# A change to a kernel

A Trainium2 kernel in raw Bass. Each change is traced through the code before it is run; then its result is given, and at the end why.

## The inputs

From the reference program:

~~~python
kernel_name = 'mk_adaln_d1_jaxref_r8_fc0b66'
~~~

The reference program's inputs, by name, type and shape:

~~~text
L0_attn_x: float32 [8, 1024, 128]
L0_attn_ln1_w: float32 [128]
L0_attn_ln1_b: float32 [128]
L0_attn_q_w: float32 [64, 128]
L0_attn_q_b: float32 [64]
L0_attn_k_w: float32 [64, 128]
L0_attn_k_b: float32 [64]
L0_attn_v_w: float32 [128, 128]
L0_attn_v_b: float32 [128]
L0_attn_o_w: float32 [128, 128]
L0_attn_o_b: float32 [128]
L0_attn_ln2_w: float32 [128]
L0_attn_ln2_b: float32 [128]
L0_attn_f1_w: float32 [512, 128]
L0_attn_f1_b: float32 [512]
L0_attn_f2_w: float32 [128, 512]
L0_attn_f2_b: float32 [128]
L0_ffn_gate_w: float32 [16, 128]
L0_ffn_gate_bias: float32 [16]
L0_ffn_w1: float32 [16, 64, 128]
L0_ffn_w2: float32 [16, 128, 64]
L0_ffn_w3: float32 [16, 64, 128]
L0_ffn_ws1: float32 [64, 128]
L0_ffn_ws2: float32 [128, 64]
L0_ffn_ws3: float32 [64, 128]
L0_c: float32 [8, 128]
L0_wmod: float32 [128, 768]
~~~

## The kernel

This version passes the check below. Parts that the changes do not touch are left out, as marked.

~~~python
from contextlib import ExitStack
import concourse.bass as bass
from concourse import mybir
F32 = mybir.dt.float32
F32R = mybir.dt.float32r
BF16 = mybir.dt.bfloat16
ALU = mybir.AluOpType
ACT = mybir.ActivationFunctionType
AX = mybir.AxisListType
P = 128
D = 128
F = 64
NSEQ = 8
STEPS = 8
TILES = 4
W = TILES * P
E = 16
NG = 4
UNITS = 8
ALLU = UNITS + 1
FC = 4
LN_EPS = 1e-5
ATTN_EPS = 1e-6
MASKED = -1e30
SENTINEL = -2e30
CHOSEN = 2e30
MLP_SLOT = 6
GA, SB, CB, GB = range(4)
ROW_SA, ROW_CA, ROW_GA = range(3)
def layer_kernel(nc, a):
    x_v = a["x"].rearrange("(q s t p) d -> q s p t d", q=2, s=STEPS, t=TILES)
    out_v = a["out"].rearrange("(q s t p) d -> q s p t d", q=2, s=STEPS, t=TILES)
    with ExitStack() as ctx:
        def sb(name, shape, dt=F32):
            return ctx.enter_context(nc.sbuf_tensor(name, shape, dt))
        def ps(name, shape):
            return ctx.enter_context(nc.psum_tensor(name, shape, F32))
        def sem(name):
            return ctx.enter_context(nc.semaphore(name))
# ... lines 40 to 46 left out
        f1b = sb("f1b", [P, FC])
        cT = sb("cT", [P, NSEQ])
        silu_c = sb("silu_c", [P, NSEQ])
        ob_row = sb("ob_row", [P, D])
        gb_row = sb("gb_row", [P, E])
# ... lines 52 to 54 left out
        gate_w = sb("gate_w", [P, E])
        modr = sb("modr", [P, 3, NSEQ, D])
        modc = sb("modc", [P, 4, NSEQ])
        gaf2b = sb("gaf2b", [P, NSEQ])
        bq = sb("bq", [P, 2])
        vb_row = sb("vb_row", [P, D])
# ... lines 61 to 91 left out
        x1 = sb("x1", [P, 2, TILES, D])
        un = sb("un", [P, 2, TILES, D])
        u2T_h = sb("u2T_h", [P, 2, W], F32R)
        u2T_l = sb("u2T_l", [P, 2, W], F32R)
# ... lines 96 to 100 left out
        X = sb("X", [P, 2, TILES, D])
# ... lines 102 to 136 left out
        psP = ps("psP", [P, 2, W])
        banks = [psA[:, :], psB[:, :], psC[:, :], psY[:, :], psR[:, 0, :], psR[:, 1, :], psP[:, 0, :], psP[:, 1, :]]
        GLO_POOL = (3, 5)
        def wait_glo(eng, s, i):
            mine = [k for k in range(2 * FC) if (k in GLO_POOL) == (i in GLO_POOL)]
            eng.wait_ge(g_lo_pool if i in GLO_POOL else g_lo_dve, len(mine) * s + mine.index(i) + 1)
        def yT_of(q):
            return psY[:, :] if q else psP[:, 1, :]
        scores, nums, kv = psP[:, :, 0:P], psR[:, :, 0:D + 1], psR[:, 0, D + 4:2 * D + 5]
        small_in, attn_in, moe_in = sem("small_in"), sem("attn_in"), sem("moe_in")
        s_silu, s_cb, s_modr_ps, s_modr_cp, s_modc_ps, s_setup = (
            sem(n) for n in ("c_silu", "c_spread", "modr_ps", "modr_copied", "modc_ps", "setup_step"))
        s_fold_ps, s_wvo, s_vb_ps, s_modr, s_weights, s_pool0 = (
            sem(n) for n in ("fold_ps", "wvo_ready", "vbias_ps", "modr_ready", "weights_ready", "pool_consts"))
        xa_in = [sem("xa_in0"), sem("xa_in1")]
# ... lines 152 to 165 left out
        S = {n: sem(n) for n in names}
# ... lines 167 to 172 left out
        ROUTE = 13
        def iterations(eng, iteration):
            iteration(None, 0, 1, 2)
            with eng.Fori(1, STEPS - 2) as t:
                iteration(t - 1, t, t + 1, t + 2)
            iteration(STEPS - 3, STEPS - 2, STEPS - 1, None)
            iteration(STEPS - 2, STEPS - 1, None, None)
            iteration(STEPS - 1, None, None, None)
        wait_value = {e.engine: e.alloc_register("wait_value") for e in (nc.sync, nc.tensor, nc.vector)}
        def stand_alone(eng, semaphore, value):
            if not isinstance(value, int):
                eng.reg_mov(wait_value[eng.engine], value)
                value = wait_value[eng.engine]
            eng.wait_ge(small_in, 16 * len(SMALL))
            eng.wait_ge(semaphore, value)
        row_order = sorted(range(NSEQ), key=lambda b: b % (NSEQ // 2))
        def seq(s, q):
            return s // 2 + NSEQ // 2 * q
        def wide(row, n=TILES):
            return row.unsqueeze(1).to_broadcast([P, n, row.shape[-1]])
        raw_w1, raw_w3, raw_w2 = X, Xo, h2T
        raw_f1, raw_f2 = g, gu
# ... lines 195 to 202 left out
        cspread = x1
        flat = lambda t3: t3[:, :, :, :].rearrange("p a b c -> p (a b c)")
        SMALL = [(cT[:, :], "cT"), (flat(wmod)[:, 0:6 * D], "wmod"), (vecs[:, :], "vecs"), (f1b[:, :], "f1b")]
        ATTN = [(raw_vw, "v_w"), (raw_owT, "o_wT"), (raw_qk[:, :], "qk_wT"), (ident[:, :], "ident"),
                (causal[:, :], "causal"), (carry[:, :], "carry"), (raw_f1[:, 0, :], "f1_wT"),
                (ob_row[:, :], "o_b_row"), (gb_row[:, :], "gate_b_row")]
        MOE = [(flat(raw_w1), "w1T"), (flat(raw_w3), "w3T"), (raw_w2[:, :, :].rearrange("p a b -> p (a b)"), "w2T"),
# ... lines 210 to 214 left out
        def _(sp):
            def rows_of(view, q, s):
                return view[q, bass.ds(s, 1), :, :, :].rearrange("o p t d -> (o p) t d")
            def load_x(dst, loaded, s):
                for q in range(2):
                    sp.dma_start(dst[:, q, :, :], rows_of(x_v, q, s)).then_inc(loaded[q], 16)
            def get(places, done):
                for dst, name in places:
                    sp.dma_start(dst, a[name]).then_inc(done, 16)
            get(SMALL, small_in)
            load_x(xa, xa_in, 0)
            get(ATTN, attn_in)
            get(MOE, moe_in)
            sp.wait_ge(u_ready, 2)
# ... lines 229 to 249 left out
        def _(pe):
            def product(out, w_h, w_l, x_h, x_l, start=True, stop=True):
                pe.matmul(out, w_h, x_h, start=start, stop=False)
                pe.matmul(out, w_l, x_h, start=False, stop=False)
                return pe.matmul(out, w_h, x_l, start=False, stop=stop)
            pe.wait_ge(small_in, 16 * len(SMALL))
            pe.wait_ge(s_cb, 1)
            wm = flat(wmod)
            for b in row_order:
                pe.matmul(banks[b][:, 0:3 * D], cspread[:, b // TILES, b % TILES, :], wm[:, 0:3 * D],
                          start=True, stop=True).then_inc(s_modr_ps, 1)
            pe.wait_ge(s_modr_cp, NSEQ)
            for j in range(4):
                last = pe.matmul(psA[:, j * NSEQ:(j + 1) * NSEQ], wm[:, (2 + j) * D:(3 + j) * D], silu_c[:, :],
                                 start=True, stop=True)
            last.then_inc(s_modc_ps, 1)
            pe.wait_ge(attn_in, 16 * len(ATTN))
            pe.matmul(psB[:, 0:D], raw_vw, raw_owT, start=True, stop=True)
            for k in range(2):
# ... lines 269 to 278 left out
            def transposes(bank, src, done):
                for t in range(TILES):
                    last = pe.transpose(bank[:, t * P:(t + 1) * P], src[:, t, :], ident[:, :])
                last.then_inc(done, 1)
            def p_transpose(p, q):
                pe.wait_ge(u1_ready, 2 * p + q + 1)
                if q == 0 and not (isinstance(p, int) and p == 0):
                    pe.wait_ge(sc_ready, TILES * p)
                transposes(psP[:, q, :], u1[:, q, :, :], u1T_ps)
            def p_v(p, q):
                pe.wait_ge(u1hi, 2 * p + q + 1)
                pe.wait_ge(u1lo, 2 * p + q + 1)
                for t in range(TILES):
                    cols = slice(t * P, (t + 1) * P)
                    last = product(psP[:, q, cols], u1T_h[:, q, cols], u1T_l[:, q, cols], wv_h[:, :], wv_l[:, :])
                last.then_inc(v_ps, 1)
            def p_qk(p, k):
                pe.wait_ge(v_ready, 2 * p + k + 1)
                for q in range(2):
                    last = product(psP[:, k, :], wqk_h[:, 2 * k + q, :], wqk_l[:, 2 * k + q, :],
                                   u1T_h[:, q, :], u1T_l[:, q, :], start=(q == 0), stop=(q == 1))
                last.then_inc(k_ps if k else q_ps, 1)
            def p_kt(p):
                pe.wait_ge(q_relu, p + 1)
                pe.wait_ge(kT_ready, p + 1)
                for t in range(TILES):
                    last = pe.transpose(psP[:, 0, t * P:(t + 1) * P], kT[:, t * P:(t + 1) * P], ident[:, :])
                last.then_inc(kt_ps, 1)
            def a_scores(c, s, t):
                if t == 0:
                    pe.wait_ge(qT_ready, s + 1)
                    pe.wait_ge(kT_ready, s + 1)
                    pe.wait_ge(kt_ready, s + 1)
                    pe.wait_ge(k_relu, s + 1)
                    if c is not None:
                        pe.wait_ge(out_ready, 2 * c + 1)
                else:
                    pe.wait_ge(sc_ready, TILES * s + t)
                cols = slice(t * P, (t + 1) * P)
                for q in range(2):
                    rows = slice(F * q, F * q + F)
                    last = pe.matmul(scores[:, q, :], kT[rows, cols], qT[rows, cols], start=True, stop=True)
                last.then_inc(sc_ps, 1)
            def a_sums(s, t):
                if t == 0:
                    pe.wait_ge(v_ready, 2 * s + 2)
                    pe.wait_ge(state_ready, s + 1)
                    if not (isinstance(s, int) and s == 0):
                        pe.wait_ge(tanh_done, s)
                        pe.wait_ge(combT_ready, s)
                else:
                    pe.wait_ge(x1_ready, TILES * s + t)
                for q in range(2):
                    rows = slice(F * q, F * q + F)
                    pe.matmul(kv[rows, :], kt[:, t, rows], v1[:, q, t, :], start=True, stop=True)
                pe.wait_ge(sc_ready, TILES * s + t + 1)
                if t:
                    pe.wait_ge(state_sum, TILES * s + t)
                cols = slice(t * P, (t + 1) * P)
                for q in range(2):
                    rows = slice(F * q, F * q + F)
                    pe.matmul(nums[:, q, :], scT[:, t % 2, q, :], v1[:, q, t, :], start=True, stop=False)
                    last = pe.matmul(nums[:, q, :], qT[rows, cols], state[rows, :], start=False, stop=True)
                last.then_inc(num_ps, 1)
            def a_transpose2(s, q):
                pe.wait_ge(u2b_ready if q else u2_ready, s + 1)
                transposes(psR[:, q, :], un[:, q, :, :], u2T_ps)
            def a_f1(c, s, i):
                q, j = i // FC, i % FC
# ... lines 348 to 358 left out
            def a_f2(s, i):
                q, j = i // FC, i % FC
                pe.wait_ge(g_hi, 2 * FC * s + i + 1)
                wait_glo(pe, s, i)
                product(psR[:, q, :], f2_h[:, j, :], f2_l[:, j, :], ghi[:, i % 3, :], glo[:, i % 3, :],
                        start=(j == 0), stop=(j == FC - 1)).then_inc(f2_ps, 1)
            def a_y2T(s, q):
                pe.wait_ge(y2_ready, 2 * s + q + 1)
                for t in range(TILES):
                    last = pe.transpose(psR[:, q, t * P:(t + 1) * P], y2[:, q, t * P:(t + 1) * P], ident[:, :])
                last.then_inc(y2T_ps, 1)
            def a_transpose3(s, q):
                pe.wait_ge(u3b_ready if q else u3_ready, s + 1)
                transposes(psR[:, q, :], un[:, q, :, :], u3T_ps)
            def a_gate(s):
                pe.wait_ge(h2_ready, 2 * s + 2)
                for k in range(8):
                    last = pe.matmul(psR[:, 0, k * E:(k + 1) * E], h2T[:, k // TILES, (k % TILES) * P:(k % TILES + 1) * P],
                                     gate_w[:, :], start=True, stop=True)
                last.then_inc(gate_ps, 1)
            def a_parts(s):
                stand_alone(pe, parts_ready, s + 1)
                wb = psR[:, 1, :].bitcast(BF16)
                for k in range(8):
                    last = pe.transpose(wb[0:3 * E, k * P:(k + 1) * P], parts[:, k, :], ident_b[:, :])
                last.then_inc(parts_ps, 1)
# ... lines 385 to 406 left out
            def c_comb(c, n):
                q, uu = n // ALLU, n % ALLU
                if uu == UNITS:
                    return
                if n == 0:
                    pe.wait_ge(combT_ready, c + 1)
                if n:
                    pe.wait_ge(hid_ready, 2 * ALLU * c + n)
                pe.matmul(psC[:, :], sel[:, uu, :], combT[:, q * W:(q + 1) * W], start=True, stop=True).then_inc(comb_ps, 1)
            def c_down(c, n, s):
                q, uu = n // ALLU, n % ALLU
                pe.wait_ge(hid_hi, 2 * ALLU * c + n + 1)
                pe.wait_ge(hid_lo, 2 * ALLU * c + n + 1)
                if n == ALLU:
                    pe.wait_ge(y_ready, 2 * c + 1)
                if n == 0 and s is None:
                    pe.wait_ge(out_ready, 2 * c)
                rows = slice(0, P) if uu < UNITS else slice(F, P)
                product(psY[:, :], w2_h[rows, uu, :], w2_l[rows, uu, :], hid_h[rows, n % 3, :], hid_l[rows, n % 3, :],
                        start=(uu == 0), stop=(uu == UNITS)).then_inc(w2_ps, 1)
            def c_yT(c, q):
                pe.wait_ge(y_ready, 2 * c + q + 1)
                if q == 0:
                    pe.wait_ge(k_relu, min(c + 3, STEPS) if isinstance(c, int) else c + 3)
                for t in range(TILES):
                    last = pe.transpose(yT_of(q)[:, t * P:(t + 1) * P], y[:, t * P:(t + 1) * P], ident[:, :])
                last.then_inc(yT_ps, 1)
            pe.wait_ge(s_weights, 1)
            for q in range(2):
                p_transpose(0, q)
            for q in range(2):
                p_v(0, q)
            for k in range(2):
                p_qk(0, k)
            p_kt(0)
            a_scores(None, 0, 0)
            a_scores(None, 0, 1)
            a_sums(0, 0)
            def iteration(c, s, p, m):
                for n in range(2 * ALLU + 2):
                    mlp = n == MLP_SLOT and s is not None
                    shared = n % ALLU == UNITS
                    if mlp:
                        if c is None:
                            pe.wait_ge(s_weights, 2)
                            pe.wait_ge(moe_in, 16 * len(MOE))
                        for i in range(2 * FC + 2):
                            if i < 2 * FC:
                                a_f1(c, s, i)
                            if c is not None and i == 1:
                                c_down(c, n - 2, s)
                            if c is not None and i == 2 * FC:
                                c_up(c, n, s)
                                c_comb(c, n)
                            if i >= 2:
                                a_f2(s, i - 2)
                    if s is not None and n == 18:
                        c_up(s, 0, None)
                    if p is not None and n == (17 if c is not None else 9):
                        p_kt(p)
                    if c is not None and shared:
                        c_down(c, n - 2, s)
                    if c is not None and 1 <= n < 2 * ALLU and not mlp:
                        c_up(c, n, s)
                    if s is not None and 1 <= n < TILES - 1:
                        a_scores(None, s, n + 1)
                    if p is not None and n == 3:
                        p_transpose(p, 0)
                        p_transpose(p, 1)
                    if s is not None and n == 7:
                        a_y2T(s, 0)
                        a_y2T(s, 1)
                    if c is not None and 1 <= n < 2 * ALLU and not mlp:
                        c_comb(c, n)
                    if s is not None and n == 11:
                        a_transpose3(s, 0)
                        a_transpose3(s, 1)
                    if s is not None and n == 12:
                        a_gate(s)
                    if p is not None and n == 5:
                        p_qk(p, 0)
                    if s is not None and n == 5:
                        a_transpose2(s, 0)
                        a_transpose2(s, 1)
                    if p is not None and n == 5:
                        p_qk(p, 1)
                    if p is not None and n == (2 * ALLU + 1 if c is not None else 13):
                        a_scores(None, p, 1)
                    if c is not None and n >= 2 and not shared and not mlp:
                        c_down(c, n - 2, s)
                    if s is not None and 1 <= n < TILES:
                        a_sums(s, n)
                    if p is not None and n == 4:
                        p_v(p, 0)
                        p_v(p, 1)
                    if c is not None and n == 12:
                        c_yT(c, 0)
                    if p is not None and n == (18 if c is not None else 11):
                        a_scores(c, p, 0)
                    if s is not None and n == 18:
                        a_parts(s)
                if s is not None:
                    c_comb(s, 0)
                if p is not None:
                    a_sums(p, 0)
                if c is not None:
                    c_yT(c, 1)
            iterations(pe, iteration)
        @block.scalar
        def _(act):
            act.wait_ge(small_in, 16 * len(SMALL))
            act.activation(silu_c[:, :], cT[:, :], ACT.Silu).then_inc(s_silu, 1)
            def normalise(dst, src, name, q):
                for t in range(TILES):
                    k = q * TILES + t
                    last = act.activation(dst[:, q, t, :], src[:, q, t, :], ACT.Identity, scale=rstd[name][:, k:k + 1],
                                          bias=shift[name][:, k:k + 1])
                return last
            def m_norm(m, q):
                act.wait_ge(shift_done["x"], m + 1)
                normalise(u, xa, "x", q).then_inc(u_ready, 1)
            def p_norm(p, q):
                act.wait_ge(shift_done["h"], p + 1)
                if not (isinstance(p, int) and p == 0):
                    act.wait_ge(kT_ready, p)
                normalise(u1, h, "h", q).then_inc(u1_ready, 1)
            def p_u1hi(p, q):
                act.wait_ge(u1T_ps, 2 * p + q + 1)
                act.activation(u1T_h[:, q, :], psP[:, q, :], ACT.Copy).then_inc(u1hi, 1)
            def p_exp(p, k):
                act.wait_ge(k_ps if k else q_ps, p + 1)
                act.activation((eQ, eK)[k].rearrange("p t d -> p (t d)"), psP[:, k, :], ACT.Exp, bias=bq[:, k:k + 1])
            def p_relu(p, k):
                if k == 0 and not (isinstance(p, int) and p == 0):
                    act.wait_ge(num_ps, TILES * p)
                act.activation((qT, kT)[k][:, :], psP[:, k, :], ACT.Relu, bias=bq[:, k:k + 1]).then_inc(k_relu if k else q_relu, 1)
            def p_kt(p):
                act.wait_ge(kt_ps, p + 1)
                act.activation(kt[:, :, :].rearrange("p t d -> p (t d)"), psP[:, 0, :], ACT.Copy).then_inc(kt_ready, 1)
            def a_norm2(s):
                act.wait_ge(shift_done["x1"], s + 1)
                normalise(un, x1, "x1", 1).then_inc(u2b_ready, 1)
            def a_norm3(s):
                act.wait_ge(shift_done["X"], s + 1)
                normalise(un, X, "X", 1).then_inc(u3b_ready, 1)
            def a_u2hi(s):
                act.wait_ge(u2T_ps, 2 * s + 1)
                act.activation(u2T_h[:, 0, :], psR[:, 0, :], ACT.Copy).then_inc(u2hi, 1)
            def a_gelu(s, i):
                act.wait_ge(f1_ps, 2 * FC * s + i + 1)
                if i >= 2:
                    act.wait_ge(g_hi, 2 * FC * s + i - 1)
                    wait_glo(act, s, i - 2)
                act.activation(gf[:, i % 2, :], (psA, psB)[i % 2][:, :], ACT.Gelu,
                               bias=f1bias[:, i % FC:i % FC + 1]).then_inc(gelu_done, 1)
            def a_y2(s, q):
                act.wait_ge(f2_ps, 2 * FC * s + FC * q + FC)
                b = seq(s, q)
                act.activation(y2[:, q, :], psR[:, q, :], ACT.Identity, scale=modc[:, GA, bass.ds(b, 1)],
                               bias=gaf2b[:, bass.ds(b, 1)]).then_inc(y2_ready, 1)
            def a_h2(s, q):
                act.wait_ge(u3T_ps, 2 * s + q + 1)
                b = seq(s, q)
                act.activation(h2T[:, q, :], psR[:, q, :], ACT.Identity, scale=modc[:, CB, bass.ds(b, 1)],
                               bias=modc[:, SB, bass.ds(b, 1)]).then_inc(h2_ready, 1)
            def a_tanh(s):
                act.wait_ge(gate_ps, s + 1)
                act.activation(th[:, :, :].rearrange("p k e -> p (k e)"), psR[:, 0, 0:8 * E], ACT.Tanh,
                               scale=0.5).then_inc(tanh_done, 1)
            def a_combT(s):
                act.wait_ge(parts_ps, s + 1)
                act.activation(combT[:, :], psR[0:3 * E, 1, :].bitcast(BF16), ACT.Copy).then_inc(combT_ready, 1)
            def c_silu(c, n):
                uu = n % ALLU
                act.wait_ge(w1_ps, 2 * ALLU * c + n + 1)
                if uu < UNITS:
                    act.activation(g[:, n % 2, :], psA[:, :], ACT.Silu).then_inc(silu_done, 1)
                else:
                    act.activation(g[F:P, n % 2, :], psC[0:F, :], ACT.Silu).then_inc(silu_done, 1)
            def c_hi(c, n):
                act.wait_ge(hid_ready, 2 * ALLU * c + n + 1)
                rows = slice(0, P) if n % ALLU < UNITS else slice(F, P)
                act.activation(hid_h[rows, n % 3, :], hid[rows, n % 3, :], ACT.Copy).then_inc(hid_hi, 1)
            def c_y(c, q):
                act.wait_ge(w2_ps, 2 * ALLU * c + ALLU * q + ALLU)
                act.activation(y[:, :], psY[:, :], ACT.Copy,
                               scale=modc[:, GB, bass.ds(seq(c, q), 1)]).then_inc(y_ready, 1)
# ... lines 594 to 652 left out
                        m_norm(m, 1)
                    if s is not None and n == 10:
                        a_norm3(s)
                    if s is not None and n == 11:
                        a_h2(s, 0)
                        a_h2(s, 1)
                    if s is not None and n == 12:
                        a_tanh(s)
                    if p is not None and n == (17 if c is not None else 10):
                        p_kt(p)
                    if s is not None and n == 18:
                        c_silu(s, 0)
                        a_combT(s)
                if c is not None:
                    c_y(c, 1)
            iterations(act, iteration)
        @block.gpsimd
        def _(pool):
            pool.memset(expo[:, :], -0.5).then_inc(s_pool0, 1)
            pool.memset(minus[:, :], -1.0).then_inc(s_pool0, 1)
            pool.memset(eps[:, :], LN_EPS).then_inc(s_pool0, 1)
            pool.wait_ge(s_pool0, 3)
            def inv_std(name, s):
                pool.wait_ge(mv_done[name], s + 1)
                pool.tensor_tensor(ve[name][:, :], mv[name][:, :, 1], eps[:, :], ALU.add).then_inc(ve_done[name], 1)
                pool.tensor_tensor(negm[name][:, :], mv[name][:, :, 0], minus[:, :], ALU.mult).then_inc(negm_done[name], 1)
                pool.wait_ge(ve_done[name], s + 1)
                pool.tensor_tensor(rstd[name][:, :], ve[name][:, :], expo[:, :], ALU.pow).then_inc(rstd_done[name], 1)
                pool.wait_ge(negm_done[name], s + 1)
                pool.wait_ge(rstd_done[name], s + 1)
                pool.tensor_tensor(shift[name][:, :], negm[name][:, :], rstd[name][:, :], ALU.mult).then_inc(shift_done[name], 1)
            def modrow(r, s, q):
                row = modr[:, r, bass.ds(seq(s, q), 1), :]
                return row.to_broadcast([P, TILES, D])
            def m_scale(m, q):
                pool.wait_ge(u_ready, 2 * m + q + 1)
                pool.tensor_tensor(u[:, q, :, :], u[:, q, :, :], modrow(ROW_CA, m, q), ALU.mult).then_inc(u_scaled, 1)
            def m_shift(m, q, halves=None):
                pool.wait_ge(u_scaled, halves or 2 * m + q + 1)
                pool.tensor_tensor(h[:, q, :, :], u[:, q, :, :], modrow(ROW_SA, m, q), ALU.add).then_inc(h_ready, 1)
            def p_hb(s, p, q):
                if s is not None:
                    pool.wait_ge(x1_ready, TILES * s + TILES)
                pool.tensor_tensor(hb[:, q, :, :], h[:, q, :, :], wide(ob_row[:, :]), ALU.add).then_inc(hb_ready, 1)
            def a_gate_x1(s, q):
                pool.wait_ge(x1_ready, TILES * s + TILES)
                pool.tensor_tensor(xg[:, q, :, :], x1[:, q, :, :], modrow(ROW_GA, s, q), ALU.mult).then_inc(x1_gated, 1)
            def a_mix(s, q):
                pool.wait_ge(x1_gated, 2 * s + q + 1)
                pool.wait_ge(xb_in[q], 16 * s + 16)
                pool.tensor_tensor(xg[:, q, :, :], xg[:, q, :, :], xb[:, q, :, :], ALU.add).then_inc(xg_ready, 1)
            def a_glo(s, i):
                pool.wait_ge(g_hi, 2 * FC * s + i + 1)
                pool.tensor_tensor(glo[:, i % 3, :], gf[:, i % 2, :], ghi[:, i % 3, :].bitcast(F32),
                                   ALU.subtract).then_inc(g_lo_pool, 1)
            def a_h2lo(s, q):
                pool.wait_ge(h2hi, 2 * s + q + 1)
                pool.tensor_tensor(h2_l[:, q, :], h2T[:, q, :], h2_h[:, q, :].bitcast(F32), ALU.subtract).then_inc(h2lo, 1)
            def c_lo(c, n):
                pool.wait_ge(hid_hi, 2 * ALLU * c + n + 1)
                pool.tensor_tensor(hid_l[:, n % 3, :], hid[:, n % 3, :], hid_h[:, n % 3, :].bitcast(F32),
                                   ALU.subtract).then_inc(hid_lo, 1)
            inv_std("x", 0)
            pool.wait_ge(s_modr, 1)
            m_scale(0, 0)
            m_shift(0, 0, halves=2)
            inv_std("h", 0)
            for q in range(2):
                p_hb(None, 0, q)
            inv_std("x", 1)
            pool.wait_ge(u1_ready, 2)
            for q in range(2):
                m_scale(1, q)
                m_shift(1, q)
            inv_std("h", 1)
            def iteration(c, s, p, m):
                for n in range(2 * ALLU + 2):
                    if c is not None and 1 <= n <= 2 * ALLU:
                        c_lo(c, n - 1)
                    if s is not None and n == 4:
                        inv_std("x1", s)
                    if s is not None and n == 5:
                        if c is None:
                            pool.wait_ge(s_modr, NSEQ // 2 + 1)
                        a_gate_x1(s, 0)
                    if s is not None and n == MLP_SLOT:
                        a_mix(s, 0)
                        a_glo(s, 3)
                        a_gate_x1(s, 1)
                        a_glo(s, 5)
                        a_mix(s, 1)
                    if p is not None and n == MLP_SLOT:
                        p_hb(s, p, 0)
                        p_hb(s, p, 1)
                    if m is not None and n == 7:
                        inv_std("x", m)
                    if s is not None and n == 9:
                        inv_std("X", s)
                    if m is not None and n == 10:
                        m_scale(m, 0)
                    if m is not None and n == 11:
                        m_shift(m, 0)
                    if m is not None and n == 12:
                        m_scale(m, 1)
                    if m is not None and n == 13:
                        m_shift(m, 1)
                    if s is not None and n == 16:
                        a_h2lo(s, 0)
                    if c is not None and n == 1:
                        a_h2lo(c, 1)
                if m is not None:
                    inv_std("h", m)
            iterations(pool, iteration)
        @block.vector
        def _(dve):
            link = [0]
            def chain(ins):
                link[0] += 1
                ins.then_inc(s_setup, 1)
                dve.wait_ge(s_setup, link[0])
            def bn(name, src, k):
                return dve.bn_stats(stats[name][:, k, :], src)
            def aggregate(name, s):
                stand_alone(dve, st_done[name], s + 1)
                for k in range(8):
                    last = dve.bn_aggr(mv[name][:, k, :], stats[name][:, k, :])
                last.then_inc(mv_done[name], 1)
            def normalise(dst, src, name, q):
                for t in range(TILES):
                    k = q * TILES + t
                    last = dve.tensor_scalar(dst[:, q, t, :], src[:, q, t, :], mv[name][:, k, 0:1],
                                             rstd[name][:, k:k + 1], ALU.subtract, ALU.mult)
                return last
            def m_stats(m, k):
                if k % TILES == 0:
                    dve.wait_ge(xa_in[k // TILES], 16 * m + 16)
                last = bn("x", xa[:, k // TILES, k % TILES, :], k)
                if k == 7:
                    last.then_inc(st_done["x"], 1)
            def p_stats(p, q, halves=None):
                dve.wait_ge(h_ready, halves or 2 * p + q + 1)
                for t in range(TILES):
                    last = bn("h", h[:, q, t, :], q * TILES + t)
                if q:
                    last.then_inc(st_done["h"], 1)
                    aggregate("h", p)
            def p_u1lo(p, q):
                dve.wait_ge(u1hi, 2 * p + q + 1)
                dve.tensor_tensor(u1T_l[:, q, :], psP[:, q, :], u1T_h[:, q, :].bitcast(F32), ALU.subtract).then_inc(u1lo, 1)
            def p_v(p, q):
                dve.wait_ge(v_ps, 2 * p + q + 1)
                dve.tensor_tensor(v1[:, q, :, 0:D], psP[:, q, :].rearrange("p (t d) -> p t d", t=TILES),
                                  wide(vb_row[:, :]), ALU.add).then_inc(v_ready, 1)
            def p_elu(p, k):
                dve.wait_ge(k_relu if k else q_relu, p + 1)
                dve.scalar_tensor_tensor(out=(qT, kT)[k][:, :], in0=(eQ, eK)[k].rearrange("p t d -> p (t d)"), scalar=1.0,
                                         in1=(qT, kT)[k][:, :], op0=ALU.min, op1=ALU.add).then_inc(kT_ready if k else qT_ready, 1)
            def a_mask(s, t):
                dve.wait_ge(sc_ps, TILES * s + t + 1)
                if t >= 2:
                    dve.wait_ge(num_ps, TILES * s + t - 1)
                dve.tensor_tensor(scT[:, t % 2, :, :], scores, wide(causal[:, :], 2), ALU.mult).then_inc(sc_ready, 1)
            def a_x1(s, t):
# ... lines 816 to 820 left out
                if t:
                    dve.wait_ge(state_sum, n - 1)
                dve.tensor_tensor(state[:, :], state[:, :], kv, ALU.add).then_inc(state_sum, 1)
                dve.tensor_scalar(den[:, t % 2, :], nums[:, :, D], ATTN_EPS, None, ALU.add).then_inc(den_ready, 1)
                dve.wait_ge(den_ready, n)
                dve.reciprocal(rden[:, t % 2, :], den[:, t % 2, :]).then_inc(rden_ready, 1)
                dve.wait_ge(rden_ready, n)
                for q in range(2):
                    last = dve.scalar_tensor_tensor(out=x1[:, q, t, :], in0=nums[:, q, 0:D], scalar=rden[:, t % 2, q:q + 1],
                                                    in1=hb[:, q, t, :], op0=ALU.mult, op1=ALU.add)
                last.then_inc(x1_ready, 1)
                if t == TILES - 1:
                    dve.wait_ge(state_sum, n)
                    dve.tensor_scalar(state[:, :], state[:, :], carry[:, bass.ds(s, 1)], None, ALU.mult).then_inc(state_ready, 1)
            def a_x1stats(s, t):
                dve.wait_ge(x1_ready, TILES * s + t + 1)
                for q in range(2):
                    last = bn("x1", x1[:, q, t, :], q * TILES + t)
                if t == TILES - 1:
                    last.then_inc(st_done["x1"], 1)
            def a_norm2(s):
                dve.wait_ge(rstd_done["x1"], s + 1)
                normalise(un, x1, "x1", 0).then_inc(u2_ready, 1)
            def a_u2hi(s):
                dve.wait_ge(u2T_ps, 2 * s + 2)
                dve.tensor_copy(u2T_h[:, 1, :], psR[:, 1, :]).then_inc(u2hi_dve, 1)
            def a_u2lo(s, q):
                dve.wait_ge(u2hi_dve if q else u2hi, s + 1)
                dve.tensor_tensor(u2T_l[:, q, :], psR[:, q, :], u2T_h[:, q, :].bitcast(F32), ALU.subtract).then_inc(u2lo, 1)
            def a_ghi(s, i):
                dve.wait_ge(gelu_done, 2 * FC * s + i + 1)
                dve.tensor_copy(ghi[:, i % 3, :], gf[:, i % 2, :]).then_inc(g_hi, 1)
                if i not in GLO_POOL:
                    dve.wait_ge(g_hi, 2 * FC * s + i + 1)
                    dve.tensor_tensor(glo[:, i % 3, :], gf[:, i % 2, :], ghi[:, i % 3, :].bitcast(F32),
                                      ALU.subtract).then_inc(g_lo_dve, 1)
            def a_X(s, q):
                dve.wait_ge(y2T_ps, 2 * s + q + 1)
                dve.wait_ge(xg_ready, 2 * s + q + 1)
                if q == 0 and not (isinstance(s, int) and s == 0):
                    dve.wait_ge(Xo_ready, 16 * s)
                dve.tensor_tensor(X[:, q, :, :], psR[:, q, :].rearrange("p (t d) -> p t d", t=TILES), xg[:, q, :, :],
                                  ALU.add).then_inc(X_ready, 1)
            def a_stats3(s, q):
                dve.wait_ge(X_ready, 2 * s + q + 1)
                for t in range(TILES):
                    last = bn("X", X[:, q, t, :], q * TILES + t)
                if q:
                    last.then_inc(st_done["X"], 1)
            def a_norm3(s):
                dve.wait_ge(rstd_done["X"], s + 1)
                normalise(un, X, "X", 0).then_inc(u3_ready, 1)
            def a_h2hi(s, q):
                dve.wait_ge(h2_ready, 2 * s + q + 1)
                dve.tensor_copy(h2_h[:, q, :], h2T[:, q, :]).then_inc(h2hi, 1)
            def a_route(s, link):
# ... lines 877 to 886 left out
                if link == 0:
                    dve.tensor_scalar(score[:, :, :], th[:, :, :], 0.5, 0.5, ALU.mult, ALU.add)
                    last = dve.scalar_tensor_tensor(out=biased[:, :, :], in0=th[:, :, :], scalar=0.5, in1=wide(gb_row[:, :], 8),
                                                    op0=ALU.mult, op1=ALU.add)
                elif link == 1:
                    last = dve.tensor_reduce(gmax[:, :], biased[:, :, :].rearrange("p k (g e) -> p (k g) e", g=NG), AX.X, ALU.max)
# ... lines 893 to 899 left out
                elif link == 5:
                    last = dve.tensor_reduce(rank[:, :], gt[:, :, :, :].rearrange("p k g e -> p (k g) e"), AX.X, ALU.add)
                elif link == 6:
                    last = dve.tensor_scalar(penalty[:, :, :].rearrange("p k g -> p (k g)"), rank[:, :], 1.5, MASKED,
                                             ALU.is_ge, ALU.mult)
                elif link == 7:
                    pen = penalty[:, :, :].unsqueeze(3).to_broadcast([P, 8, NG, E // NG])
                    last = dve.tensor_tensor(cand[:, :, 0:E].rearrange("p k (g e) -> p k g e", g=NG),
                                             biased[:, :, :].rearrange("p k (g e) -> p k g e", g=NG), pen, ALU.add)
                elif link == 8:
                    for k in range(8):
                        last = dve.max(top[:, k, :], cand[:, k, 0:E])
                elif link == 9:
                    last = dve.memset(top[:, :, 4:8], SENTINEL)
                elif link == 10:
                    for k in range(8):
                        last = dve.match_replace(marked[:, k, :], top[:, k, :], cand[:, k, :], CHOSEN)
                elif link == 11:
                    for dst in (comb[:, :, :], parts[:, :, 0:E]):
                        last = dve.scalar_tensor_tensor(out=dst, in0=marked[:, :, 0:E], scalar=CHOSEN / 2,
                                                        in1=score[:, :, :], op0=ALU.is_ge, op1=ALU.mult)
                elif link == 12:
                    for dst in (rest[:, :, :], parts[:, :, E:2 * E]):
                        last = dve.tensor_tensor(dst, comb[:, :, :], parts[:, :, 0:E], ALU.subtract)
                else:
                    last = dve.tensor_tensor(parts[:, :, 2 * E:3 * E], rest[:, :, :], parts[:, :, E:2 * E], ALU.subtract)
                    last.then_inc(parts_ready, 1)
                    return
                last.then_inc(route, 1)
            def c_gu(c, n):
                q, uu = n // ALLU, n % ALLU
                dve.wait_ge(silu_done, 2 * ALLU * c + n + 1)
                if uu == UNITS:
                    dve.tensor_tensor(hid[F:P, n % 3, :], psC[F:P, :], g[F:P, n % 2, :], ALU.mult).then_inc(hid_ready, 1)
                    return
                i = 2 * UNITS * c + UNITS * q + uu + 1
                dve.wait_ge(w3_ps, i)
                dve.tensor_tensor(gu[:, n % 2, :], psB[:, :], g[:, n % 2, :], ALU.mult).then_inc(gu_ready, 1)
            def c_hidden(c, n):
                q, uu = n // ALLU, n % ALLU
                if uu == UNITS:
                    return
                i = 2 * UNITS * c + UNITS * q + uu + 1
                dve.wait_ge(gu_ready, i)
                dve.wait_ge(comb_ps, i)
                dve.tensor_tensor(hid[:, n % 3, :], psC[:, :], gu[:, n % 2, :], ALU.mult).then_inc(hid_ready, 1)
            def c_out(c, q):
                dve.wait_ge(yT_ps, 2 * c + q + 1)
                dve.wait_ge(Xo_ready, 16 * c + 16)
                if isinstance(c, int) and c > 0:
                    dve.wait_ge(stored[q], 16 * c)
                dve.tensor_tensor(o[:, q, :, :], yT_of(q).rearrange("p (t d) -> p t d", t=TILES), Xo[:, q, :, :],
                                  ALU.add).then_inc(out_ready, 1)
            def split(hi, lo, src):
                chain(dve.tensor_copy(hi, src))
                return dve.tensor_tensor(lo, src, hi.bitcast(F32), ALU.subtract)
            def sign_of(v, sign):
                chain(dve.tensor_scalar(sign, v, 0.0, 2.0, ALU.is_ge, ALU.mult))
                chain(dve.tensor_scalar(sign, sign, 1.0, None, ALU.subtract))
            def clamp(v, sign):
                chain(dve.tensor_tensor(v, v, sign, ALU.mult))
                return dve.scalar_tensor_tensor(out=v, in0=v, scalar=0.25, in1=sign, op0=ALU.max, op1=ALU.mult)
            dve.memset(v1[:, :, :, D:D + 1], 1.0)
            dve.memset(cand[:, :, E:E + 4], SENTINEL)
            dve.memset(state[:, :], 0.0).then_inc(state_ready, 1)
            dve.wait_ge(s_silu, 1)
            dve.tensor_copy(flat(cspread).rearrange("p (b m) -> p b m", b=NSEQ),
                            silu_c[:, :].unsqueeze(2).to_broadcast([P, NSEQ, P])).then_inc(s_cb, 1)
            for k in range(8):
                m_stats(0, k)
            aggregate("x", 0)
            for i, b in enumerate(row_order):
                dve.wait_ge(s_modr_ps, i + 1)
                dve.tensor_copy(modr[:, :, b, :], banks[b][:, 0:3 * D].rearrange("p (r d) -> p r d", r=3)).then_inc(s_modr_cp, 1)
                if i % 2:
                    dve.wait_ge(s_modr_cp, i + 1)
                    for k in (b - NSEQ // 2, b):
                        last = dve.tensor_scalar(modr[:, ROW_CA, k, :], modr[:, ROW_CA, k, :], 1.0, None, ALU.add)
                    last.then_inc(s_modr, 1)
            row = lambda r: modr[:, r, :, :].rearrange("p b d -> p (b d)")
            modrow = lambda r: modr[:, r, NSEQ // 2:NSEQ // 2 + 1, :].to_broadcast([P, TILES, D])
            dve.wait_ge(s_modr, 1)
            dve.wait_ge(u_ready, 2)
            dve.tensor_tensor(u[:, 1, :, :], u[:, 1, :, :], modrow(ROW_CA), ALU.mult).then_inc(u_scaled, 1)
            dve.wait_ge(u_scaled, 2)
            dve.tensor_tensor(h[:, 1, :, :], u[:, 1, :, :], modrow(ROW_SA), ALU.add).then_inc(h_ready, 1)
            dve.wait_ge(small_in, 16 * len(SMALL))
            dve.wait_ge(s_fold_ps, 1)
            chain(dve.tensor_copy(wvo, psB[:, 0:D]))
            dve.tensor_copy(ln1b_sp, vecs[:, LN1B:LN1B + 1].to_broadcast([P, P]))
            dve.tensor_copy(vb_sp, vecs[:, VB:VB + 1].to_broadcast([P, P])).then_inc(s_wvo, 1)
            for q in range(2):
                p_stats(0, q, halves=2)
            dve.wait_ge(s_modc_ps, 1)
            dve.tensor_tensor(bq[:, :], psC[:, 0:2], vecs[:, QB:QB + 2], ALU.add)
            dve.tensor_tensor(f1bias[:, :], psY[:, 0:FC], f1b[:, :], ALU.add)
            chain(dve.tensor_copy(modc[:, :, :], psA[:, 0:4 * NSEQ].rearrange("p (j b) -> p j b", j=4)))
            dve.wait_ge(attn_in, 16 * len(ATTN))
            dve.tensor_scalar(gb_row[:, :], gb_row[:, :], 0.5, None, ALU.add)
            qk = raw_qk[:, :]
            chain(dve.tensor_scalar(qk, qk, vecs[:, LN1W:LN1W + 1], None, ALU.mult))
            split(wqk_h[:, :, :].rearrange("p a b -> p (a b)"), wqk_l[:, :, :].rearrange("p a b -> p (a b)"), qk)
            dve.wait_ge(s_vb_ps, 1)
            chain(dve.tensor_copy(vb_row[:, :], psR[:, 0, 0:D]))
            chain(dve.tensor_scalar(wvo, wvo, vecs[:, LN1W:LN1W + 1], None, ALU.mult))
            split(wv_h[:, :], wv_l[:, :], wvo).then_inc(s_weights, 1)
            for k in range(8):
                m_stats(1, k)
            aggregate("x", 1)
            def split_moe(hi, lo, src):
                return split(hi[:, 0:UNITS, :].rearrange("p a b -> p (a b)"), lo[:, 0:UNITS, :].rearrange("p a b -> p (a b)"), src)
            p_u1lo(0, 0)
            p_u1lo(0, 1)
            chain(dve.tensor_scalar(raw_f1[:, 0, :], raw_f1[:, 0, :], vecs[:, LN2W:LN2W + 1], None, ALU.mult))
            split(f1_h[:, :, :].rearrange("p a b -> p (a b)"), f1_l[:, :, :].rearrange("p a b -> p (a b)"), raw_f1[:, 0, :])
            chain(dve.tensor_scalar(modc[:, CB, :], modc[:, CB, :], 1.0, None, ALU.add))
            for gate in (GA, GB):
                sign_of(modc[:, gate, :], rank[:, 0:NSEQ])
                chain(clamp(modc[:, gate, :], rank[:, 0:NSEQ]))
            chain(dve.tensor_scalar(gaf2b[:, :], modc[:, GA, :], vecs[:, F2B:F2B + 1], None, ALU.mult))
            p_v(0, 0)
            dve.wait_ge(moe_in, 16 * len(MOE))
            split_moe(w1_h, w1_l, flat(raw_w1))
            p_v(0, 1)
            split_moe(w3_h, w3_l, flat(raw_w3))
            p_elu(0, 0)
            sign_of(row(ROW_GA), flat(un))
            p_elu(0, 1)
            split(f2_h[:, :, :].rearrange("p a b -> p (a b)"), f2_l[:, :, :].rearrange("p a b -> p (a b)"), raw_f2[:, 0, :])
            split(w1_h[:, UNITS, :], w1_l[:, UNITS, :], raw_sh[:, 0, 0:P])
            split(w2_h[F:P, UNITS, :], w2_l[F:P, UNITS, :], raw_sh[F:P, 1, 0:P])
            a_mask(0, 0)
            a_mask(0, 1)
            clamp(row(ROW_GA), flat(un)).then_inc(s_modr, 1)
            def rest_of_setup(n):
                if n == 0:
                    for q in range(2):
                        p_stats(1, q)
                elif n == 1:
                    split_moe(w2_h, w2_l, raw_w2[:, :, :].rearrange("p a b -> p (a b)")).then_inc(s_weights, 1)
            route_slots = {13: (0, 3), 14: (3, 6), 15: (6, 9), 16: (9, 11), 17: (11, 14)}
            def iteration(c, s, p, m):
                for n in range(2 * ALLU + 2):
                    if n == MLP_SLOT and s is not None:
                        for i in range(2 * FC):
                            a_ghi(s, i)
                            if m is not None:
                                m_stats(m, i)
                    links = list(range(*route_slots.get(n, (0, 0)))) if s is not None else []
                    if n == 2 * ALLU - 1:
                        while len(links) > 1:
                            a_route(s, links.pop(0))
                    if c is not None and 1 <= n < 2 * ALLU:
                        c_gu(c, n)
                    if s is not None and n == 8:
                        a_stats3(s, 1)
                    if s is not None and n == 9:
                        aggregate("X", s)
                    if s is not None and 1 <= n < TILES - 1:
                        a_mask(s, n + 1)
                    if links:
                        a_route(s, links.pop(0))
                    if c is not None and 1 <= n < 2 * ALLU:
                        c_hidden(c, n)
                    for link in links:
                        a_route(s, link)
                    if m is not None and n == MLP_SLOT:
                        aggregate("x", m)
                    if p is not None and n == 3:
                        p_u1lo(p, 0)
                        p_u1lo(p, 1)
                    if s is not None and n < TILES:
                        a_x1(s, n)
                        a_x1stats(s, n)
                        if n == TILES - 1:
                            aggregate("x1", s)
                        if c is None:
                            rest_of_setup(n)
                    if p is not None and n == 4:
                        p_v(p, 0)
                        p_v(p, 1)
                    if s is not None and n == 4:
                        a_norm2(s)
                    if s is not None and n == 5:
                        a_u2lo(s, 0)
                        a_u2hi(s)
                        a_u2lo(s, 1)
                    if s is not None and n == 7:
                        a_X(s, 0)
                        a_X(s, 1)
                        a_stats3(s, 0)
                    if p is not None and n == (11 if c is not None else 9):
                        p_elu(p, 0)
                        p_elu(p, 1)
                    if s is not None and n == 10:
                        a_norm3(s)
                    if c is not None and n == 1:
                        a_h2hi(c, 1)
                    if s is not None and n == 12:
                        a_h2hi(s, 0)
                    if c is not None and n == 12:
                        c_out(c, 0)
                    if m is not None and n == 17:
                        p_stats(m, 0)
                    if p is not None and n == (18 if c is not None else 12):
                        a_mask(p, 0)
                    if s is not None and n == 18:
                        c_gu(s, 0)
                    if m is not None and n == 18:
                        p_stats(m, 1)
                if p is not None:
                    a_mask(p, 1)
# ... lines 1112 to 1116 left out
def kernel(**inputs):
# ... lines 1118 to 1121 left out
    def get(name):
        return np.asarray(inputs["L0_" + name])
    qT, kT = get("attn_q_w").T, get("attn_k_w").T
    none = np.zeros_like(qT)
    two = lambda v: np.concatenate([v, v])
    vecs = [get("attn_ln1_w"), get("attn_ln1_b"), get("attn_ln2_w"), get("attn_ln2_b"), two(get("attn_q_b")),
            two(get("attn_k_b")), get("attn_v_b"), get("attn_f2_b")]
    chunks = lambda wT: wT.reshape(-1, P, wT.shape[1]).transpose(1, 0, 2).reshape(P, -1)
    w2 = get("ffn_w2").transpose(0, 2, 1).reshape(E * F, D)
    index = np.arange(P)
    group = np.arange(NG)
    spread = np.arange(3 * E)[:, None, None] % E == 2 * np.arange(UNITS)[:, None] + index // F
    arrays = {
# ... lines 1135 to 1146 left out
        "lower": np.tile((group < group[:, None]).astype(np.float32).reshape(1, -1), (P, 1)),
        "carry": np.tile((np.arange(STEPS) % 2 == 0).astype(np.float32), (P, 1)),
# ... lines 1149 to 1152 left out
    a = {n: nc.dram_tensor(f"in_{n}", v.shape, mybir.dt.from_np(v.dtype), kind="ExternalInput").ap()
# ... lines 1154 to 1156 left out
    a["out"] = nc.dram_tensor("out", arrays["x"].shape, F32, kind="ExternalOutput").ap()
# ... lines 1158 to 1161 left out
~~~

## The check

Each version is built for the chip and then run in the instruction-level simulator with its race detector on. The run must end, and the outputs must be finite and agree with the reference within bounds. A version can fail by a data race, a semaphore race, a deadlock, NaN or inf, wrong values, a read of memory that it has not written, or a refusal by the build. The simulator fills memory that was never written with NaN and refuses most reads of bytes that still belong to an earlier tile.

## Change 1, to the kernel above

~~~diff
--- before.py
+++ after.py
@@ -476,6 +476,8 @@
                     if s is not None and n == 7:
                         a_y2T(s, 0)
                         a_y2T(s, 1)
+                    if c is not None and n == ALLU:
+                        c_down(c, n - 2, s)
                     if c is not None and 1 <= n < 2 * ALLU and not mlp:
                         c_comb(c, n)
                     if s is not None and n == 11:
@@ -492,7 +494,7 @@
                         p_qk(p, 1)
                     if p is not None and n == (2 * ALLU + 1 if c is not None else 13):
                         a_scores(None, p, 1)
-                    if c is not None and n >= 2 and not shared and not mlp:
+                    if c is not None and n >= 2 and n != ALLU and not shared and not mlp:
                         c_down(c, n - 2, s)
                     if s is not None and 1 <= n < TILES:
                         a_sums(s, n)
@@ -968,28 +970,31 @@
             for k in range(8):
                 m_stats(0, k)
             aggregate("x", 0)
-            for i, b in enumerate(row_order):
-                dve.wait_ge(s_modr_ps, i + 1)
-                dve.tensor_copy(modr[:, :, b, :], banks[b][:, 0:3 * D].rearrange("p (r d) -> p r d", r=3)).then_inc(s_modr_cp, 1)
-                if i % 2:
-                    dve.wait_ge(s_modr_cp, i + 1)
-                    for k in (b - NSEQ // 2, b):
-                        last = dve.tensor_scalar(modr[:, ROW_CA, k, :], modr[:, ROW_CA, k, :], 1.0, None, ALU.add)
-                    last.then_inc(s_modr, 1)
-            row = lambda r: modr[:, r, :, :].rearrange("p b d -> p (b d)")
+            def modulation_rows(pair):
+                for i in (2 * pair, 2 * pair + 1):
+                    b = row_order[i]
+                    dve.wait_ge(s_modr_ps, i + 1)
+                    dve.tensor_copy(modr[:, :, b, :], banks[b][:, 0:3 * D].rearrange("p (r d) -> p r d", r=3)).then_inc(s_modr_cp, 1)
+                dve.wait_ge(s_modr_cp, 2 * pair + 2)
+                for b in row_order[2 * pair:2 * pair + 2]:
+                    last = dve.tensor_scalar(modr[:, ROW_CA, b, :], modr[:, ROW_CA, b, :], 1.0, None, ALU.add)
+                last.then_inc(s_modr, 1)
+            for pair in range(NSEQ // 2 - 1):
+                modulation_rows(pair)
             modrow = lambda r: modr[:, r, NSEQ // 2:NSEQ // 2 + 1, :].to_broadcast([P, TILES, D])
             dve.wait_ge(s_modr, 1)
             dve.wait_ge(u_ready, 2)
             dve.tensor_tensor(u[:, 1, :, :], u[:, 1, :, :], modrow(ROW_CA), ALU.mult).then_inc(u_scaled, 1)
             dve.wait_ge(u_scaled, 2)
             dve.tensor_tensor(h[:, 1, :, :], u[:, 1, :, :], modrow(ROW_SA), ALU.add).then_inc(h_ready, 1)
+            modulation_rows(NSEQ // 2 - 1)
+            for q in range(2):
+                p_stats(0, q, halves=2)
             dve.wait_ge(small_in, 16 * len(SMALL))
             dve.wait_ge(s_fold_ps, 1)
             chain(dve.tensor_copy(wvo, psB[:, 0:D]))
             dve.tensor_copy(ln1b_sp, vecs[:, LN1B:LN1B + 1].to_broadcast([P, P]))
             dve.tensor_copy(vb_sp, vecs[:, VB:VB + 1].to_broadcast([P, P])).then_inc(s_wvo, 1)
-            for q in range(2):
-                p_stats(0, q, halves=2)
             dve.wait_ge(s_modc_ps, 1)
             dve.tensor_tensor(bq[:, :], psC[:, 0:2], vecs[:, QB:QB + 2], ALU.add)
             dve.tensor_tensor(f1bias[:, :], psY[:, 0:FC], f1b[:, :], ALU.add)
@@ -1023,14 +1028,15 @@
             p_v(0, 1)
             split_moe(w3_h, w3_l, flat(raw_w3))
             p_elu(0, 0)
-            sign_of(row(ROW_GA), flat(un))
+            gate_a = modr[:, ROW_GA, :, :].rearrange("p b d -> p (b d)")
+            sign_of(gate_a, flat(un))
             p_elu(0, 1)
             split(f2_h[:, :, :].rearrange("p a b -> p (a b)"), f2_l[:, :, :].rearrange("p a b -> p (a b)"), raw_f2[:, 0, :])
             split(w1_h[:, UNITS, :], w1_l[:, UNITS, :], raw_sh[:, 0, 0:P])
             split(w2_h[F:P, UNITS, :], w2_l[F:P, UNITS, :], raw_sh[F:P, 1, 0:P])
             a_mask(0, 0)
             a_mask(0, 1)
-            clamp(row(ROW_GA), flat(un)).then_inc(s_modr, 1)
+            clamp(gate_a, flat(un)).then_inc(s_modr, 1)
             def rest_of_setup(n):
                 if n == 0:
                     for q in range(2):
~~~

### Trace

1. The diff, hunk by hunk.
 - PE, first addition: at `n == ALLU` (n = 9), `c_down(c, 7, s)` is issued before `c_comb(c, 9)`. It touches psY, psC, hid_h, hid_l, `w2_ps` and `comb_ps`.
 - PE, second: the later `c_down` guard gains `n != ALLU`.
 - DVE setup: the copy loop becomes `modulation_rows(pair)`. Pairs 0 to 2 run before the u/h work and pair 3 after it. It touches modr, all eight banks, `s_modr_ps`, `s_modr_cp` and `s_modr`.
 - DVE setup: `p_stats(0, q, halves=2)` moves ahead of the waits on `small_in` and `s_fold_ps` and ahead of the wvo copy. It touches h, stats["h"], mv["h"], `st_done` and `mv_done`.
 - DVE: lambda `row` is replaced by `gate_a` at its two uses.

2. Is `c_down` called once per unit, in order? At n = 8, `shared` holds and `c_down(c, 6)` is issued. At n = 9 the new call issues 7 and the old one is barred. At n = 10 it issues 8. The psY group 0..8 keeps its order, with start at uu = 0 and stop at uu = 8. At n = 9 no other printed PE call lies between the old and new places except `c_comb(c, 9)`, so the change is one swap.

3. Can the swap deadlock? `c_down(c, 7)` waits for `hid_hi` and `hid_lo` at 18c + 8. Pool issues `c_lo(c, 7)` at n = 8, after `hid_hi` 18c + 8. That needs `hid_ready` 18c + 8 from `c_hidden(c, 7)`, whose `comb_ps` comes from `c_comb(c, 7)` at PE n = 7. The only user of the comb for unit 9 is `c_hidden(c, 9)`. The ACT position of `c_hi` is left out, but `c_hi(c, 7)` itself waits only for `hid_ready` 18c + 8. Nothing printed makes it need comb 9.

4. Is slot reuse weakened? Unit 10 writes hid slot 1, which unit 7 used. `c_hidden(c, 10)` waits for the comb issued at PE n = 10, after `c_down(c, 7)` in either version. The Trainium skill's TensorE page says matmuls start and complete in program order, so that increment follows the reads of unit 7. For `c_comb(c, 9)`, `pe.wait_ge(hid_ready, 2 * ALLU * c + n)` still guards psC. The swap closes.

5. Counts of the new copy loop. `row_order` is 0, 4, 1, 5, 2, 6, 3, 7. Pair 0 waits for `s_modr_ps` 1 and 2, copies b = 0 and 4, waits for `s_modr_cp` 2, adds 1.0 to both ROW_CA rows and raises `s_modr` to 1. Pair 1 reaches cp 4 and `s_modr` 2; pair 2 reaches cp 6 and `s_modr` 3; pair 3 reaches cp 8 and `s_modr` 4. The clamp makes 5, which matches pool's `pool.wait_ge(s_modr, NSEQ // 2 + 1)`. All counts agree with the old loop.

6. Can a bank of pair 3 be overwritten while the copy is postponed? Its banks are psY (b = 3) and psP[:, 1] (b = 7). PE holds at `pe.wait_ge(s_modr_cp, NSEQ)` before its next matmul, so both banks stay intact. Does the postponement deadlock? DVE meanwhile waits for `s_modr` 1 (already met), `u_ready` 2 (ACT `m_norm`, from pool's inv_std("x", 0)) and `u_scaled` 2 (one from pool's `m_scale(0, 0)`, one from DVE itself). None of these printed chains needs cp 8. The b = 4 row used by `modrow` is from pair 0. This closes.

7. `gate_a` has the same access pattern as `row(ROW_GA)`. It is defined after all copies and before both uses. No printed line still uses the removed `row`.

8. The moved `p_stats`: are its own inputs ready? It waits for `h_ready` 2, one from DVE's own add and one from pool's `m_shift(0, 0, halves=2)`. `aggregate("h", 0)` then waits for `small_in` and `st_done["h"]` 1. Those reads are ordered.

9. What did the old position supply to those who wait for `mv_done["h"]`? Before, DVE passed `dve.wait_ge(s_fold_ps, 1)` first. PE's fold products read the attention weights, after `pe.wait_ge(attn_in, 16 * len(ATTN))`; the increment line is left out, but `s_fold_ps` guards DVE's copy of the first fold result in psB. So `mv_done["h"]` = 1 carried the landing of all ATTN loads. Now it comes before any such wait.

10. Who leans on that? Pool's setup is printed whole: `inv_std("x", 0)`, `pool.wait_ge(s_modr, 1)`, `m_scale(0, 0)`, `m_shift(0, 0, halves=2)`, `inv_std("h", 0)`, then `p_hb(None, 0, q)`. With s None, `p_hb` skips its only wait and executes `pool.tensor_tensor(hb[:, q, :, :], h[:, q, :, :], wide(ob_row[:, :]), ALU.add)`. The tile ob_row is filled by the ATTN entry `(ob_row[:, :], "o_b_row")`, whose completion raises only `attn_in`. Pool has no wait on `attn_in`.

11. Does another path still order this load before the read? The waits now ahead of `mv_done["h"]`, DVE's own on `st_done` aside, are:
 - `s_silu` and `small_in`, from the SMALL loads;
 - `xa_in` 16, from the x loads;
 - `s_modr_ps` 1 to 8, raised by PE before its `attn_in` wait;
 - `s_modr_cp` and `s_modr`, DVE's own;
 - `u_ready` 2, `u_scaled` 2 and `h_ready` 2.
 None carries `attn_in`. ACT's setup order is in left-out lines. `m_norm` itself waits only for `shift_done["x"]`, and its operands come from x data.

12. Does the sync queue order the loads? x is issued before ATTN, and completion of x says nothing of later DMAs. The Trainium skill's DMA page says only the full completion count shows that data landed and that nothing orders DMAs across engines. ob_row's load is eighth of nine in ATTN, so even its issue is not tied to this read.

13. Another dependant of the early `mv_done["h"]` is ACT's `p_norm(0, q)`: unless a wait in the left-out lines holds it, it could now write u1 before PE's fold. Whether raw_vw, raw_owT or wvo lie in u1 is in left-out lines, so nothing is claimed. DVE's own later read of gb_row keeps `dve.wait_ge(attn_in, 16 * len(ATTN))`.

14. Weighing. The PE swap, the counts, the banks and the rename hold. The lost order is on ob_row: a DMA writes it and pool reads it in `p_hb(None, 0, q)` with no printed wait between them. This is in setup, before any main iteration, and the missing edge exists on every schedule. If the load happened to be late on a chip, stale bytes would also enter hb. The forecast is a data race on ob_row; the remaining doubt is a hidden `attn_in` wait on ACT ahead of `m_norm`.

Verdict before the run: it fails with a data race (chance of passing: 9 in 100).

### Result

The version failed with a data race.

~~~text
RaceCondition: Single-core race (core 0)
READ(ob_row) without proper synchronization with prior op WRITE(ob_row) that updates attn_in to 128, but this READ only waited on attn_in >= 0. The prior op is SDMA packets on HWDGE queue of SP (qSPDynamicHW) engines 0,1,2,3,4,5,6,7,8,9,10,11,12,13,14,15 (#13 on engine 0).
Prior Instruction I-65 :  SP DMACopy out=[dt.float32@ob_row_set:[[128, 128], [1, 128]]] in=[dt.float32@in_o_b_set:[[0, 128], [1, 128]]] queue=qSPDynamicHW mode=Copy oob_is_err=True cce_op=AluOpType.bypass single_packet=False ant_dge_precooked=True  update:S[attn_in]+=16
Current Instruction I-3276 :  PL TensorTensor out=[dt.float32@hb_set:[[1024, 128], [1, 512]]] in=[dt.float32@h_set:[[1024, 128], [1, 512]], dt.float32@ob_row_set:[[128, 128], [0, 4], [1, 128]]] op=AluOpType.add  update:S[hb_ready]++1
~~~

## Trying a fix

Step 10 found it. `WRITE(ob_row)` is I-65, whose increment brings `attn_in` to 128; `READ(ob_row)` is I-3276, the hb add, with `attn_in >= 0`. Nine ATTN loads total 144, so pool must wait for `16 * len(ATTN)`. Placed before `p_hb`, the wait keeps `p_stats` early.

~~~diff
--- before.py
+++ after.py
@@ -720,4 +720,5 @@
             m_shift(0, 0, halves=2)
             inv_std("h", 0)
+            pool.wait_ge(attn_in, 16 * len(ATTN))
             for q in range(2):
                 p_hb(None, 0, q)
~~~

The full count of 144 orders all ATTN loads before both `p_hb(None, 0, q)` calls. The sync queue issues those loads before it waits for `u_ready`, so no cycle arises. The other printed ATTN readers have their own waits. The remaining risk is a left-out placement: `p_norm(0, q)` may now write u1 while a raw weight stored there is still live. That is unlikely, since wvo also stayed live beyond the old `p_stats`. Chance of passing: 83 in 100.

The patched version passed the check.

The run confirms that the full count of 144 before both `p_hb(None, 0, q)` calls cures the fault; the patched version was not run on a chip. The wait gives up any overlap of those two adds with ATTN loads still in flight. The early `p_stats` stays. The forecast's remark on u1 guessed at left-out placements; the pass shows no fault there.

## Why change 1 failed

By the Trainium skill's DMA page, only the full completion count shows that data landed; an intermediate value of a shared semaphore does not tell which bytes have. Before the change, `dve.wait_ge(s_fold_ps, 1)` ahead of `p_stats` protected the read indirectly, through `mv_done["h"]`. Change 1 put `p_stats` ahead of that wait, and Pool reads ob_row in `p_hb(None, 0, q)` with no wait of its own on `attn_in`. A chip could be harmed too: a late load would put stale bytes into hb.

The trace in hindsight. The forecast was right. Steps 9 to 11 decided it. Step 12's "eighth of nine" recounts correctly. Step 9 rested partly on the left-out `s_fold_ps` increment. Step 11 left ACT's setup order open, and step 14 kept a hidden `attn_in` wait there as its doubt; the message settles that no such wait reached Pool's read. Step 13's question about u1 and the raw weights lay in left-out lines; the patched version adds no wait on ACT and passed, so the simulator objects to nothing there.

To carry over. When a block that raises a semaphore is moved ahead of waits on the same engine, list what each consumer of that semaphore was getting from those waits, above all the landing of DMA loads that the consumer reads without a wait of its own.
